# A change to a kernel

A Trainium2 kernel in raw Bass. Each change is traced through the code before it is run; then its result is given, and at the end why.

## The kernel

This version passes the check below. Lines that stand in the diff are not repeated here, as marked.

~~~python
import concourse.bass as bass
from concourse import mybir
from contextlib import ExitStack
def cond_resid_kernel(nc: bass.Bass, a, out):
    f32, f32r = mybir.dt.float32, mybir.dt.float32r
    ALU, ACT, AX = mybir.AluOpType, mybir.ActivationFunctionType, mybir.AxisListType
    B, C, L = a["x"].shape
    GROUP = a["W0"].shape[0]
    TAPS = a["W0"].shape[1] // C
    G = C // GROUP
    PH = C // GROUP
    N = L // PH
    BLK = (PH + TAPS - 1) // PH
    HALO = BLK // 2
    K = a["e0"].shape[0]
    KI = K + 1
    DMA = 16
    ODD = 2
    ctx = ExitStack()
    with ctx:
        def sb(name, shape, dt=f32):
            return ctx.enter_context(nc.sbuf_tensor(name, shape, dt))
        def sem(name):
            return ctx.enter_context(nc.semaphore(name))
        x_in = sb("x_in", [C, ODD, L])
        x_ch = sb("x_ch", [C, PH, N])
        x_ph = sb("x_ph", [C, G, N])
        x_hi = sb("x_hi", [C, G, N + 2 * HALO], f32r)
# ... lines 29 to 40 stand in the diff
        mix = [sb(f"mix{l}", [C, B, KI]) for l in range(2)]
# ... lines 42 to 58 stand in the diff
        side = sb("side", [C, 1])
        cw = [sb(f"cw{l}", [C, C]) for l in range(2)]
        w0 = [sb(f"w0_{l}", [C, C]) for l in range(2)]
        w1 = [sb(f"w1_{l}", [C, C]) for l in range(2)]
        w2 = [sb(f"w2_{l}", [C, K]) for l in range(2)]
        b0 = [sb(f"b0_{l}", [C, 1]) for l in range(2)]
        b1 = [sb(f"b1_{l}", [C, 1]) for l in range(2)]
        b2 = [sb(f"b2_{l}", [1, K]) for l in range(2)]
        bias_k = [sb(f"bias_k{l}", [K, C]) for l in range(2)]
        h1 = [sb(f"h1_{l}", [C, B]) for l in range(2)]
        h2 = [sb(f"h2_{l}", [C, B]) for l in range(2)]
        top = [sb(f"top{l}", [B, 1]) for l in range(2)]
        total = [sb(f"total{l}", [B, 1]) for l in range(2)]
        share = [sb(f"share{l}", [B, 1]) for l in range(2)]
        att = [sb(f"att{l}", [B, KI]) for l in range(2)]
# ... lines 74 to 84 stand in the diff
        ident_ready = sem("identity_ready")
        h1_done = sem("hidden1_in_psum")
        h1_ready = sem("hidden1_in_sbuf")
        h2_done = sem("hidden2_in_psum")
        h2_ready = sem("hidden2_in_sbuf")
        score_done = sem("scores_in_psum")
        top_ready = sem("score_maximum_negated")
        exp_ready = sem("exponentials_ready")
        share_ready = sem("one_over_their_sum")
        att_ready = sem("attention_ready")
        diag_ready = sem("attention_on_diagonal")
        att_t_done = sem("attention_transposed_in_psum")
        att_t_ready = sem("attention_transposed_in_sbuf")
        mix_done = sem("mix_third_in_psum")
        mix_copied = sem("mix_third_in_sbuf")
        bias_l_done = sem("layer_bias_in_psum")
        bias_l_ready = sem("layer_bias_in_sbuf")
        ctx_done = sem("context_in_psum")
        ctx_ready = sem("context_bias_in_sbuf")
        masks_ready = sem("spread_and_group_masks")
        bias4_g_ready = sem("bias4_masked_by_group")
        bias4_done = sem("bias4_in_psum")
        bias4_all = sem("bias4_in_sbuf")
        eye_ready = sem("identity_expert_written")
        band_zeroed = sem("band_zeroed")
        band_ready = sem("band_with_residual")
        w_hi_ready = sem("conv_weights_high")
# ... lines 112 to 133 stand in the diff
        x4_moved = sem("x4_moved_to_channel_rows")
        x_joined = sem("x_out_phases_joined")
        x_stored = [sem(f"x_stored{n}") for n in range(ODD)]
        SETUP_LOADS = [(cond_t, a["cond_t"]), (side, a["side"])]
        for l in range(2):
            SETUP_LOADS += [(w0[l], a[f"w0_{l}"]), (w1[l], a[f"w1_{l}"]), (w2[l], a[f"w2_{l}"]),
                            (b0[l], a[f"b0_{l}"]), (b1[l], a[f"b1_{l}"]), (b2[l], a[f"b2_{l}"]),
                            (cw[l], a[f"cw{l}"]), (bias_k[l], a[f"bias_k{l}"])]
        EXPERT_LOADS = 2
        ALL_ZEROED = 2 + 4 * 2
        THIRDS = 3
        THIRD = B * KI // THIRDS
        ALL_LOADED = DMA * (len(SETUP_LOADS) + EXPERT_LOADS)
        def wait(eng, s, value):
            if not (isinstance(value, int) and value <= 0):
                eng.wait_ge(s, value)
        block = ctx.enter_context(nc.Block())
        @block.sync
        def _(sp):
            def load(b, slot):
                sp.dma_start(x_in[:, slot, :], a["x"][b, :, :]).then_inc(x_loaded[slot], DMA)
            def move_x(b):
                for g in range(G):
                    sp.dma_start(x_ph[:, g, :], x_ch[GROUP * g:GROUP * (g + 1), :, :]
                                 ).then_inc(x_moved, DMA)
            def move_x1(b, g):
                sp.wait_ge(x1_ready, G * b + g + 1)
                sp.dma_start(x1_ch[GROUP * g:GROUP * (g + 1), :, :], x1_ph[:, g, :]
                             ).then_inc(x1_moved, DMA)
            def move_x4(b):
                wait(sp, x_joined, b)
                for g in range(G):
                    sp.wait_ge(x4_ready, G * b + g + 1)
                    sp.dma_start(x4_ch[GROUP * g:GROUP * (g + 1), :, :],
# ... lines 168 to 174 stand in the diff
                if whole or b + 3 < B:
                    load(b + 3, (slot + 3) % ODD)
                for g in range(1, G):
                    move_x1(b, g)
                if whole or b >= 1:
                    move_x4(b - 1)
                if whole or b >= 2:
                    store(b - 2, slot)
            def place_taps(l):
# ... lines 184 to 190 stand in the diff
                        sp.dma_start(band[l][rows, ms[0]:ms[-1] + 1, q, :, :],
                                     w[:, first:first + PH * (len(ms) - 1) + 1:PH, :, :]
                                     ).then_inc(taps_placed[l], DMA)
# ... lines 194 to 200 stand in the diff
            for b in range(2):
                step(b, b, whole=False)
            with sp.Fori(1, (B - 4) // 2) as i:
                for odd in range(ODD):
# ... lines 205 to 210 stand in the diff
            store(B - 1, 1)
            for slot in range(ODD):
                sp.wait_ge(x_stored[slot], DMA * B // ODD)
        @block.gpsimd
        def _(pool):
            pool.memset(ident[:, :], 0.0).then_inc(zeroed, 1)
            pool.memset(ones[:, :], 1.0).then_inc(zeroed, 1)
            for h in (x_hi, x_lo, x3_hi, x3_lo):
                for edge in (h[:, :, 0:HALO], h[:, :, N + HALO:N + 2 * HALO]):
                    pool.memset(edge.bitcast(f32), 0.0).then_inc(zeroed, 1)
            for l in range(2):
                pool.memset(band[l][:, :, :, :, :], 0.0).then_inc(band_zeroed, 1)
            pool.wait_ge(zeroed, ALL_ZEROED)
            pool.affine_select(out=ident[:, :], in_=ident[:, :], compare_op=ALU.not_equal, fill=1.0,
                               base=0, pattern=[[-1, C]], channel_multiplier=1
# ... lines 226 to 243 stand in the diff
                nc.scalar.activation(h1[l][:, :], bank[l][:, 0:B], ACT.Gelu, bias=b0[l][:, :]
                                     ).then_inc(h1_ready, 1)
            for l in range(2):
# ... lines 247 to 252 stand in the diff
                                     accum_out=total[l][:, :]).then_inc(exp_ready, 1)
            def join(b, slot, turn):
                act.wait_ge(x4_moved, DMA * G * (b + 1))
                wait(act, x_stored[slot], DMA * turn)
                nc.scalar.copy(x_out[:, slot, :].rearrange("c (n p) -> c p n", p=PH), x4_ch[:, :, :]
                               ).then_inc(x_joined, 1)
            def evacuate_x1(b):
# ... lines 260 to 296 stand in the diff
            dve.wait_ge(ident_ready, 1)
            nc.vector.tensor_reduce(in_rank[:, :], ident[:, :].rearrange("p (g c) -> p c g", g=G),
                                    AX.X, ALU.add).then_inc(masks_ready, 1)
# ... lines 300 to 308 stand in the diff
            for l in range(2):
                nc.vector.tensor_copy(expert[l][:, K, :], ident[:, :]).then_inc(eye_ready, 1)
                nc.vector.memset(att[l][:, K:KI], 1.0).then_inc(eye_ready, 1)
            dve.wait_ge(s_in, ALL_LOADED)
            for l, to in enumerate((bias1, bias4_ch)):
                dve.wait_ge(ctx_done, l + 1)
                nc.vector.tensor_scalar(to[:, :], bank[6 + l][:, 0:B], side[:, :], None, ALU.add
                                        ).then_inc(ctx_ready, 1)
            dve.wait_ge(ctx_ready, 2)
# ... lines 318 to 342 stand in the diff
                    whole = band[l][:, m, :, :, :].rearrange("r q g o -> r g o q")
                    hi, lo = (w[l][:, m, :, :].rearrange("r g (o q) -> r g o q", q=PH)
                              for w in (w_hi, w_lo))
                    nc.vector.tensor_copy(hi, whole).then_inc(w_hi_ready, 1)
# ... lines 347 to 358 stand in the diff
                dve.wait_ge(share_ready, l + 1)
                nc.vector.tensor_scalar(att[l][:, 0:K], att[l][:, 0:K], share[l][:, :], None, ALU.mult
                                        ).then_inc(att_ready, 1)
                dve.wait_ge(att_ready, l + 1)
                dve.wait_ge(eye_ready, 4)
                nc.vector.tensor_tensor(att_diag[l].rearrange("p (b k) -> p b k", k=KI),
                                        att[l][:, :].unsqueeze(1).broadcast_to([B, B, KI]),
                                        ident[0:B, 0:B].unsqueeze(2).broadcast_to([B, B, KI]), ALU.mult
                                        ).then_inc(diag_ready, 1)
            for l in range(2):
                dve.wait_ge(att_t_done, l + 1)
                nc.vector.tensor_copy(att_t[l][:, :], bank[l][0:K, 0:B]).then_inc(att_t_ready, 1)
            for l in range(2):
                for n in range(THIRDS):
                    dve.wait_ge(mix_done, THIRDS * l + n + 1)
                    nc.vector.tensor_copy(
                        mix[l][:, :, :].rearrange("p b k -> p (b k)")[:, n * THIRD:(n + 1) * THIRD],
                        bank[2 + n][:, 0:THIRD]).then_inc(mix_copied, 1)
            for l in range(2):
                dve.wait_ge(bias_l_done, l + 1)
                nc.vector.tensor_copy(bias_l[l][:, :], bank[l][:, 0:B]).then_inc(bias_l_ready, 1)
            dve.wait_ge(bias4_done, 1)
            nc.vector.tensor_copy(bias4[:, :, :].rearrange("p g b -> p (g b)"), bank[7][:, 0:G * B]
                                  ).then_inc(bias4_all, 1)
            dve.wait_ge(mix_copied, 2 * THIRDS)
            dve.wait_ge(bias4_all, 1)
            dve.wait_ge(bias_l_ready, 2)
            def mix_experts(b, l):
                wait(dve, mix_ready, 2 * b + l)
                nc.vector.tensor_tensor(weighted[:, :, :], expert[l][:, :, :],
                                        mix[l][:, b, :].unsqueeze(2).broadcast_to([C, KI, C]),
                                        ALU.mult).then_inc(weighted_ready, 1)
# ... lines 391 to 438 stand in the diff
            for l in range(2):
                nc.tensor.matmul(bank[l][:, 0:B], w0[l][:, :], cond_t[:, :], start=True, stop=True
                                 ).then_inc(h1_done, 1)
            for l in range(2):
                nc.tensor.matmul(bank[6 + l][:, 0:B], cw[l][:, :], cond_t[:, :], start=True, stop=True
                                 ).then_inc(ctx_done, 1)
            for l in range(2):
                pe.wait_ge(h1_ready, l + 1)
                nc.tensor.matmul(bank[2 + l][:, 0:B], w1[l][:, :], h1[l][:, :], start=True, stop=True
                                 ).then_inc(h2_done, 1)
            pe.wait_ge(ident_ready, 1)
            for l in range(2):
                pe.wait_ge(h2_ready, l + 1)
                nc.tensor.matmul(bank[4 + l][0:B, 0:K], h2[l][:, :], w2[l][:, :], start=True, stop=False)
# ... lines 453 to 459 stand in the diff
            for l in range(2):
                pe.wait_ge(h1_ready, l + 1)
                pe.wait_ge(att_ready, l + 1)
                nc.tensor.transpose(bank[l][0:K, 0:B], att[l][:, 0:K], ident[0:B, 0:B]
                                    ).then_inc(att_t_done, 1)
            for l in range(2):
                pe.wait_ge(diag_ready, l + 1)
                for n in range(THIRDS):
                    if l == 0:
                        pe.wait_ge(exp_ready, 2)
                    else:
                        pe.wait_ge(mix_copied, n + 1)
                    nc.tensor.matmul(bank[2 + n][:, 0:THIRD], ones[0:B, :],
                                     att_diag[l][:, n * THIRD:(n + 1) * THIRD], start=True, stop=True
                                     ).then_inc(mix_done, 1)
            for l in range(2):
                pe.wait_ge(att_t_ready, l + 1)
                nc.tensor.matmul(bank[l][:, 0:B], bias_k[l][:, :], att_t[l][:, :], start=True,
                                 stop=True).then_inc(bias_l_done, 1)
# ... lines 479 to 494 stand in the diff
                    elif isinstance(b, int) and b == 1:
                        pe.wait_ge(x1_ready, g + 3)
                    elif not isinstance(b, int) or b >= 2:
                        pe.wait_ge(x4_ready, G * (b - 2) + g + 3)
# ... lines 499 to 508 stand in the diff
                        pe.wait_ge(x4_ready, G * (b - 1) + g + 3)
                    else:
                        pe.wait_ge(x1_ready, G * (b + 1) + g + 3)
# ... lines 512 to 537 stand in the diff
                conv1(b)
                if not isinstance(b, int) or b >= 1:
                    conv4(b - 1)
                middle(b)
            pe.wait_ge(w_lo_ready, BLK)
            step(0)
            pe.wait_ge(w_lo_ready, 2 * BLK)
            step(1)
            with pe.Fori(2, B) as b:
                step(b)
            conv4(B - 1, after_x4=True)
def kernel(**inputs):
    import numpy as np
    import concourse.bacc as bacc
    from concourse.bass_utils import run_bass_kernel_spmd
    def grouped(w):
        out_c, in_c, k = w.shape
        return w.reshape(out_c // in_c, in_c, in_c, k).transpose(2, 3, 0, 1).reshape(in_c, -1)
    v = {n: np.asarray(x) for n, x in inputs.items()}
    laid = {
        "x": v["x"], "cond_t": v["cond_128"].T, "side": v["fside_S_0"][:, None],
        "W0": grouped(v["L0_cond_weight"]), "W1": grouped(v["L3_cond_weight"]),
        "cw0": v["L0_cond_c_weight"].T, "cw1": v["L3_cond_c_weight"].T,
        "e0": v["L1_cond_weight"][..., 0], "e1": v["L2_cond_weight"][..., 0].transpose(0, 2, 1),
    }
    for l in range(2):
        n = f"L{l + 1}_cond_"
        laid |= {f"w0_{l}": v[n + "W0"], f"w1_{l}": v[n + "W1"], f"w2_{l}": v[n + "W2"],
                 f"b0_{l}": v[n + "b0"][:, None], f"b1_{l}": v[n + "b1"][:, None],
                 f"b2_{l}": v[n + "b2"][None, :], f"bias_k{l}": v[n + "bias_k"]}
    nc = bacc.Bacc("TRN2", target_bir_lowering=False, num_devices=1)
    arrays, args = {}, {}
    for name, x in laid.items():
        x = np.ascontiguousarray(x)
        arrays[f"in_{name}"] = x
        args[name] = nc.dram_tensor(f"in_{name}", x.shape, mybir.dt.from_np(x.dtype),
                                    kind="ExternalInput").ap()
    out = nc.dram_tensor("out", v["x"].shape, mybir.dt.from_np(v["x"].dtype),
                         kind="ExternalOutput").ap()
    cond_resid_kernel(nc, args, out)
    return run_bass_kernel_spmd(nc, [arrays], core_ids=[0]).results[0]["out"]
~~~

## The check

Each version is built for the chip and then run in the instruction-level simulator with its race detector on. The run must end, and the outputs must be finite and agree with the reference within bounds. A version can fail by a data race, a semaphore race, a deadlock, NaN or inf, wrong values, a read of memory that it has not written, or a refusal by the build. The simulator fills memory that was never written with NaN and refuses most reads of bytes that still belong to an earlier tile. The race detector takes semaphore waits and drains, with what follows from them, as order. Queue order serves between TensorE's matmuls and transposes, except in the row-tile case below; on another engine it does not order a compute instruction's write after an earlier compute instruction's read, whatever the distance. It also counts as data races, when nothing orders them, two engines on one PSUM bank and 32-partition quadrant, reads included; two matmuls from different row tiles of one tiling mode into one bank and quadrant; and two Pool instructions in which different Q7 cores both read or both write the same 16 partitions, the cores being counted from each operand's start partition. A wait on an engine's compute instruction covers its earlier compute instructions. Most reads of SBUF or PSUM bytes last written under another tensor's name are refused, padding included.

## Change 1, to the kernel above

~~~diff
--- before.py
+++ after.py
@@ -29,12 +29,17 @@
         x_lo = sb("x_lo", [C, G, N + 2 * HALO], f32r)
         x1_ph = sb("x1_ph", [C, G, N])
         x1_ch = sb("x1_ch", [C, PH, N])
+        x1_hi = sb("x1_hi", [C, PH, N], f32r)
+        x1_lo = sb("x1_lo", [C, PH, N], f32r)
+        x3_ch = sb("x3_ch", [C, PH, N])
+        x3_ph = sb("x3_ph", [C, G, N])
         x3_hi = sb("x3_hi", [C, G, N + 2 * HALO], f32r)
         x3_lo = sb("x3_lo", [C, G, N + 2 * HALO], f32r)
         x4_ph = sb("x4_ph", [C, G, N])
         x4_ch = sb("x4_ch", [C, PH, N])
         x_out = sb("x_out", [C, ODD, L])
-        band = [sb(f"band{l}", [C, BLK, PH, G, GROUP]) for l in range(2)]
+        band = [x_out[:, l, 0:BLK * PH * C].rearrange("r (m q g o) -> r m q g o", m=BLK, q=PH, g=G)
+                for l in range(2)]
         w_hi = [sb(f"w_hi{l}", [C, BLK, G, C], f32r) for l in range(2)]
         w_lo = [sb(f"w_lo{l}", [C, BLK, G, C], f32r) for l in range(2)]
         expert = [sb(f"expert{l}", [C, KI, C]) for l in range(2)]
@@ -42,17 +47,17 @@
         weighted = sb("weighted", [C, KI, C])
         mixed = [sb(f"mixed{l}", [C, C]) for l in range(2)]
         m_t = sb("m_t", [C, C])
+        m_hi = sb("m_hi", [C, C], f32r)
+        m_lo = sb("m_lo", [C, C], f32r)
         bias1 = sb("bias1", [C, B])
         bias_l = [sb(f"bias_l{l}", [C, B]) for l in range(2)]
         bias4_ch = sb("bias4_ch", [C, B])
         bias4 = sb("bias4", [C, G, B])
-        vec_g = sb("vec_g", [C, G])
-        bias3_now = sb("bias3_now", [C, G])
+        bias3_now = sb("bias3_now", [C, 1])
         bias4_now = sb("bias4_now", [C, G])
         ident = sb("ident", [C, C])
         ones = sb("ones", [C, C])
         in_rank = sb("in_rank", [C, GROUP])
-        spread_qc = sb("spread_qc", [C, PH, GROUP])
         spread_cq = sb("spread_cq", [C, GROUP, PH])
         in_group = sb("in_group", [C, G])
         cond_t = sb("cond_t", [C, B])
@@ -74,11 +79,13 @@
         att_t = [sb(f"att_t{l}", [K, B]) for l in range(2)]
         att_diag = [t.rearrange("p g n -> p (g n)")[:, 0:B * KI] for t in (x1_ch[0:B, :, :], x4_ch[0:B, :, :])]
         bias4_g = x4_ph[:, 0, 0:G * B].rearrange("p (g b) -> p g b", g=G)
-        bank = [ctx.enter_context(nc.psum_tensor(f"bank{n}", [C, N], f32)) for n in range(8)]
+        pair = [ctx.enter_context(nc.psum_tensor(f"pair{n}", [C, 2, N], f32)) for n in range(2)]
+        quad = ctx.enter_context(nc.psum_tensor("quad", [C, PH, N], f32))
+        bank = [pair[0][:, 0, :], pair[0][:, 1, :], *(quad[:, n, :] for n in range(PH)),
+                pair[1][:, 0, :], pair[1][:, 1, :]]
         conv_bank = bank[0:2]
-        mid_bank = bank[2:2 + G]
-        prep = bank[6]
-        m_ps, v_ps, b_ps = prep[:, 0:C], prep[:, C:C + 1], prep[:, C + 4:C + 4 + G]
+        mid_bank = quad
+        m_ps, v_ps = bank[6][:, 0:C], bank[6][:, C:C + 1]
         s_in = sem("setup_loaded")
         taps_placed = [sem(f"conv_taps_placed{l}") for l in range(2)]
         zeroed = sem("ident_ones_halos_filled")
@@ -112,22 +119,23 @@
         w_lo_ready = sem("conv_weights_low")
         weighted_ready = sem("experts_weighted")
         x_loaded = [sem(f"x_loaded{n}") for n in range(ODD)]
-        x_cut = sem("x_cut_in_phases")
+        x_cut = sem("x_half_cut_in_phases")
         x_moved = sem("x_moved_to_phase_rows")
-        x_split = sem("x_split")
+        x_hi_ready = sem("x_high_ready")
+        x_lo_ready = sem("x_low_ready")
         conv1_done = sem("conv1_group_done")
         x1_ready = sem("x1_group_evacuated")
         x1_moved = sem("x1_moved_to_channel_rows")
         mix_ready = sem("mixed_matrices_ready")
         m_done = sem("middle_matrix_in_psum")
-        m_ready = sem("middle_matrix_in_sbuf")
+        m_ready = sem("middle_matrix_split")
         v_done = sem("middle_vector_in_psum")
-        v_ready = sem("middle_vector_masked")
-        b_done = sem("middle_bias_in_psum")
-        b_ready = sem("middle_bias_in_sbuf")
-        mid_done = sem("middle_group_done")
-        x3_hi_ready = sem("x3_high_ready")
-        x3_lo_ready = sem("x3_low_ready")
+        bias3_ready = sem("x3_bias_ready")
+        x1_split = sem("x1_phase_split")
+        mid_done = sem("middle_phase_done")
+        x3_ready = sem("x3_half_evacuated")
+        x3_moved = [sem(f"x3_group{g}_moved_to_phase_rows") for g in range(G)]
+        x3_split = sem("x3_group_split")
         bias4_ready = sem("bias4_ready")
         conv4_done = sem("conv4_group_done")
         x4_ready = sem("x4_group_evacuated")
@@ -168,7 +176,14 @@
                                  x4_ph[:, g, :]).then_inc(x4_moved, DMA)
             def store(b, slot):
                 sp.dma_start(out[b, :, :], x_out[:, slot, :]).then_inc(x_stored[slot], DMA)
+            def move_x3(b):
+                sp.wait_ge(x3_ready, 2 * b + 2)
+                for g in range(G):
+                    sp.dma_start(x3_ph[:, g, :], x3_ch[GROUP * g:GROUP * (g + 1), :, :]
+                                 ).then_inc(x3_moved[g], DMA)
             def step(b, slot, whole=True):
+                if whole or b >= 1:
+                    move_x3(b - 1)
                 move_x1(b, 0)
                 if whole or b + 1 < B:
                     move_x(b + 1)
@@ -184,7 +199,7 @@
                 sp.wait_ge(band_zeroed, l + 1)
                 w = a[f"W{l}"].rearrange("c (k g o) -> c k g o", k=TAPS, g=G)
                 for p in range(PH):
-                    rows = (slice(p, PH * (GROUP - 1) + p + 1, PH), slice(GROUP * p, GROUP * (p + 1)))[l]
+                    rows = slice(p, PH * (GROUP - 1) + p + 1, PH)
                     for q in range(PH):
                         ms = [m for m in range(BLK) if 0 <= PH * m + p - q < TAPS]
                         first = PH * ms[0] + p - q
@@ -194,7 +209,7 @@
             load(0, 0)
             load(1, 1)
             place_taps(0)
-            sp.wait_ge(x_cut, 1)
+            sp.wait_ge(x_cut, 2)
             move_x(0)
             load(2, 0)
             place_taps(1)
@@ -205,6 +220,7 @@
                     step(2 * i + odd, odd)
             for b in range(B - 4, B):
                 step(b, b % ODD, whole=False)
+            move_x3(B - 1)
             move_x4(B - 1)
             store(B - 2, 0)
             sp.wait_ge(x_joined, B)
@@ -226,18 +242,25 @@
                                ).then_inc(ident_ready, 1)
         @block.scalar
         def _(act):
-            def cut(b, slot, turn):
-                act.wait_ge(x_loaded[slot], DMA * (turn + 1))
-                wait(act, x_moved, DMA * G * b)
-                nc.scalar.copy(x_ch[:, :, :], x_in[:, slot, :].rearrange("c (n p) -> c p n", p=PH)
+            def cut(b, slot, turn, half):
+                if half == 0:
+                    act.wait_ge(x_loaded[slot], DMA * (turn + 1))
+                    wait(act, x_moved, DMA * G * b)
+                phases = slice(half * PH // 2, (half + 1) * PH // 2)
+                nc.scalar.copy(x_ch[:, phases, :],
+                               x_in[:, slot, :].rearrange("c (n p) -> c p n", p=PH)[:, phases, :]
                                ).then_inc(x_cut, 1)
+            def round_x(b):
+                act.wait_ge(x_moved, DMA * G * (b + 1))
+                wait(act, conv1_done, G * b)
+                nc.scalar.copy(x_hi[:, :, HALO:N + HALO], x_ph[:, :, :]).then_inc(x_hi_ready, 1)
             for to, of in SETUP_LOADS:
                 act.dma_start(to[:, :], of).then_inc(s_in, DMA)
             for l in range(2):
                 act.dma_start(expert[l][:, 0:K, :], a[f"e{l}"].rearrange("k r c -> r k c")
                               ).then_inc(s_in, DMA)
-            cut(0, 0, 0)
-            cut(1, 1, 0)
+            for half in range(2):
+                cut(0, 0, 0, half)
             act.wait_ge(s_in, ALL_LOADED)
             for l in range(2):
                 act.wait_ge(h1_done, l + 1)
@@ -247,6 +270,7 @@
                 act.wait_ge(h2_done, l + 1)
                 nc.scalar.activation(h2[l][:, :], bank[2 + l][:, 0:B], ACT.Gelu, bias=b1[l][:, :]
                                      ).then_inc(h2_ready, 1)
+            round_x(0)
             for l in range(2):
                 act.wait_ge(top_ready, l + 1)
                 nc.scalar.activation(att[l][:, 0:K], bank[4 + l][0:B, 0:K], ACT.Exp, bias=top[l][:, :],
@@ -260,37 +284,52 @@
                 wait(act, x1_moved, DMA * G * b)
                 for g in range(G):
                     act.wait_ge(conv1_done, G * b + g + 1)
-                    nc.scalar.copy(x1_ph[:, g, :], conv_bank[g % 2][:, :]).then_inc(x1_ready, 1)
-            def evacuate_x4(b):
-                act.wait_ge(bias4_ready, b + 1)
-                wait(act, x4_moved, DMA * G * b)
-                for g in range(G):
-                    act.wait_ge(conv4_done, G * b + g + 1)
-                    nc.scalar.activation(x4_ph[:, g, :], conv_bank[g % 2][:, :], ACT.Identity,
-                                         bias=bias4_now[:, g:g + 1]).then_inc(x4_ready, 1)
-            def round_x3(b):
-                act.wait_ge(b_ready, b + 1)
-                for g in range(G):
-                    act.wait_ge(mid_done, G * b + g + 1)
-                    nc.scalar.activation(x3_hi[:, g, HALO:N + HALO], mid_bank[g][:, :], ACT.Identity,
-                                         bias=bias3_now[:, g:g + 1]).then_inc(x3_hi_ready, 1)
+                    nc.scalar.copy(x1_ph[:, g, :], conv_bank[g % 2]).then_inc(x1_ready, 1)
+            def evacuate_x4(b, g):
+                if g == 0:
+                    act.wait_ge(bias4_ready, b + 1)
+                    wait(act, x4_moved, DMA * G * b)
+                act.wait_ge(conv4_done, G * b + g + 1)
+                nc.scalar.activation(x4_ph[:, g, :], conv_bank[g % 2], ACT.Identity,
+                                     bias=bias4_now[:, g:g + 1]).then_inc(x4_ready, 1)
+            def evacuate_x3(b):
+                act.wait_ge(bias3_ready, b + 1)
+                for half in range(2):
+                    act.wait_ge(mid_done, PH * b + PH // 2 * (half + 1))
+                    phases = slice(half * PH // 2, (half + 1) * PH // 2)
+                    nc.scalar.activation(x3_ch[:, phases, :], mid_bank[:, phases, :], ACT.Identity,
+                                         bias=bias3_now[:, :]).then_inc(x3_ready, 1)
             def step(b, slot, turn, first=False, last=False):
                 evacuate_x1(b)
+                if not (last and slot == 1):
+                    round_x(b + 1)
+                if not first:
+                    evacuate_x4(b - 1, 0)
+                    evacuate_x4(b - 1, 1)
                 if not last:
-                    cut(b + 2, slot, turn + 1)
+                    cut(b + 2, slot, turn + 1, 0)
                 if not first:
-                    evacuate_x4(b - 1)
-                round_x3(b)
+                    evacuate_x4(b - 1, 2)
+                if not last:
+                    cut(b + 2, slot, turn + 1, 1)
+                if not first:
+                    evacuate_x4(b - 1, 3)
+                evacuate_x3(b)
                 if not first:
                     join(b - 1, 1 - slot, turn - 1 + slot)
+            for half in range(2):
+                cut(1, 1, 0, half)
             for b in range(2 * ODD):
                 step(b, b % ODD, b // ODD, first=(b == 0))
+                if b == 0:
+                    act.wait_ge(w_lo_ready, 2 * BLK)
             with act.Fori(2, B // ODD - 1) as i:
                 for odd in range(ODD):
                     step(ODD * i + odd, odd, i)
             for b in range(B - ODD, B):
                 step(b, b % ODD, b // ODD, last=True)
-            evacuate_x4(B - 1)
+            for g in range(G):
+                evacuate_x4(B - 1, g)
             join(B - 1, (B - 1) % ODD, (B - 1) // ODD)
         @block.vector
         def _(dve):
@@ -300,9 +339,6 @@
             nc.vector.tensor_reduce(in_group[:, :], ident[:, :].rearrange("p (g c) -> p g c", g=G),
                                     AX.X, ALU.add).then_inc(masks_ready, 1)
             dve.wait_ge(masks_ready, 2)
-            nc.vector.tensor_copy(spread_qc[:, :, :],
-                                  in_rank[:, :].unsqueeze(1).broadcast_to([C, PH, GROUP])
-                                  ).then_inc(masks_ready, 1)
             nc.vector.tensor_copy(spread_cq[:, :, :],
                                   in_rank[:, :].unsqueeze(2).broadcast_to([C, GROUP, PH])
                                   ).then_inc(masks_ready, 1)
@@ -318,25 +354,17 @@
             nc.vector.tensor_tensor(bias4_g, bias4_ch[:, :].unsqueeze(1).broadcast_to([C, G, B]),
                                     in_group[:, :].unsqueeze(2).broadcast_to([C, G, B]), ALU.mult
                                     ).then_inc(bias4_g_ready, 1)
-            def split_x(b):
-                dve.wait_ge(x_moved, DMA * G * (b + 1))
-                wait(dve, conv1_done, G * b)
-                nc.vector.tensor_copy(x_hi[:, :, HALO:N + HALO], x_ph[:, :, :]).then_inc(x_split, 1)
-                dve.wait_ge(x_split, 2 * b + 1)
+            def low_x(b):
+                dve.wait_ge(x_hi_ready, b + 1)
                 nc.vector.tensor_tensor(x_lo[:, :, HALO:N + HALO], x_ph[:, :, :],
                                         x_hi[:, :, HALO:N + HALO].bitcast(f32), ALU.subtract
-                                        ).then_inc(x_split, 1)
+                                        ).then_inc(x_lo_ready, 1)
             def conv_weights(l):
                 dve.wait_ge(taps_placed[l], DMA * PH * PH)
-                middle = band[l][:, HALO, :, :, :]
-                if l == 0:
-                    middle = middle.rearrange("r q g o -> r g o q")
-                    same = ident[:, :].rearrange("r (o q) -> r o q", q=PH)
-                else:
-                    middle = middle.rearrange("r q g o -> r g q o")
-                    same = ident[:, :].rearrange("r (q o) -> r q o", q=PH)
+                middle = band[l][:, HALO, :, :, :].rearrange("r q g o -> r g o q")
+                same = ident[:, :].rearrange("r (o q) -> r o q", q=PH)
                 nc.vector.tensor_tensor(middle, middle,
-                                        same.unsqueeze(1).broadcast_to([C, G, *same.shape[1:]]),
+                                        same.unsqueeze(1).broadcast_to([C, G, GROUP, PH]),
                                         ALU.add).then_inc(band_ready, 1)
                 dve.wait_ge(band_ready, l + 1)
                 for m in range(BLK):
@@ -347,12 +375,12 @@
                     dve.wait_ge(w_hi_ready, BLK * l + m + 1)
                     nc.vector.tensor_tensor(lo, whole, hi.bitcast(f32), ALU.subtract
                                             ).then_inc(w_lo_ready, 1)
-            conv_weights(0)
-            split_x(0)
             for l in range(2):
                 dve.wait_ge(score_done, l + 1)
                 nc.vector.tensor_reduce(top[l][:, :], bank[4 + l][0:B, 0:K], AX.X, ALU.max, negate=True
                                         ).then_inc(top_ready, 1)
+            conv_weights(0)
+            low_x(0)
             for l in range(2):
                 dve.wait_ge(exp_ready, l + 1)
                 nc.vector.reciprocal(share[l][:, :], total[l][:, :]).then_inc(share_ready, 1)
@@ -391,48 +419,60 @@
                 dve.wait_ge(weighted_ready, 2 * b + l + 1)
                 nc.vector.tensor_reduce(mixed[l][:, :], weighted[:, :, :].rearrange("p k c -> p c k"),
                                         AX.X, ALU.add).then_inc(mix_ready, 1)
-            def copy_m(b):
+            def split_m(b):
                 dve.wait_ge(m_done, b + 1)
                 nc.vector.tensor_copy(m_t[:, :], m_ps).then_inc(m_ready, 1)
-            def mask_vector(b):
+                dve.wait_ge(m_ready, 3 * b + 1)
+                nc.vector.tensor_copy(m_hi[:, :], m_t[:, :]).then_inc(m_ready, 1)
+                dve.wait_ge(m_ready, 3 * b + 2)
+                nc.vector.tensor_tensor(m_lo[:, :], m_t[:, :], m_hi[:, :].bitcast(f32), ALU.subtract
+                                        ).then_inc(m_ready, 1)
+            def set_bias3(b):
+                wait(dve, x3_ready, 2 * b)
                 dve.wait_ge(v_done, b + 1)
-                nc.vector.scalar_tensor_tensor(vec_g[:, :], v_ps.broadcast_to([C, G]),
-                                               bias_l[1][:, bass.ds(b, 1)], in_group[:, :],
-                                               op0=ALU.add, op1=ALU.mult).then_inc(v_ready, 1)
-            def copy_bias3(b):
-                dve.wait_ge(b_done, b + 1)
-                nc.vector.tensor_copy(bias3_now[:, :], b_ps).then_inc(b_ready, 1)
+                nc.vector.tensor_scalar(bias3_now[:, :], v_ps, bias_l[1][:, bass.ds(b, 1)], None,
+                                        ALU.add).then_inc(bias3_ready, 1)
+            def split_x1(b):
+                dve.wait_ge(x1_moved, DMA * G * (b + 1))
+                for q in range(PH):
+                    nc.vector.tensor_copy(x1_hi[:, q, :], x1_ch[:, q, :]).then_inc(x1_split, 1)
+                    dve.wait_ge(x1_split, 2 * (PH * b + q) + 1)
+                    nc.vector.tensor_tensor(x1_lo[:, q, :], x1_ch[:, q, :],
+                                            x1_hi[:, q, :].bitcast(f32), ALU.subtract
+                                            ).then_inc(x1_split, 1)
+            def split_x3(b):
+                for g in range(G):
+                    dve.wait_ge(x3_moved[g], DMA * (b + 1))
+                    hi, lo = (x[:, g, HALO:N + HALO] for x in (x3_hi, x3_lo))
+                    nc.vector.tensor_copy(hi, x3_ph[:, g, :]).then_inc(x3_split, 1)
+                    dve.wait_ge(x3_split, 2 * (G * b + g) + 1)
+                    nc.vector.tensor_tensor(lo, x3_ph[:, g, :], hi.bitcast(f32), ALU.subtract
+                                            ).then_inc(x3_split, 1)
             def set_bias4(b):
                 wait(dve, x4_ready, G * b)
                 nc.vector.tensor_scalar(bias4_now[:, :], bias4[:, :, b], 0.0, None, ALU.add
                                         ).then_inc(bias4_ready, 1)
-            def low_x3(b):
-                for g in range(G):
-                    dve.wait_ge(x3_hi_ready, G * b + g + 1)
-                    nc.vector.scalar_tensor_tensor(x3_lo[:, g, HALO:N + HALO], mid_bank[g][:, :],
-                                                   bias3_now[:, g:g + 1],
-                                                   x3_hi[:, g, HALO:N + HALO].bitcast(f32),
-                                                   op0=ALU.add, op1=ALU.subtract
-                                                   ).then_inc(x3_lo_ready, 1)
-            def step(b, last=False):
-                copy_m(b)
+            def step(b, first=False, last=False):
+                split_m(b)
                 if not last:
                     mix_experts(b + 1, 0)
-                mask_vector(b)
+                if not first:
+                    split_x3(b - 1)
+                set_bias3(b)
                 if not last:
                     mix_experts(b + 1, 1)
-                copy_bias3(b)
+                split_x1(b)
                 if not last:
-                    split_x(b + 1)
+                    low_x(b + 1)
                 set_bias4(b)
-                low_x3(b)
             for l in range(2):
                 mix_experts(0, l)
             conv_weights(1)
-            step(0)
+            step(0, first=True)
             with dve.Fori(1, B - 1) as b:
                 step(b)
             step(B - 1, last=True)
+            split_x3(B - 1)
         @block.tensor
         def _(pe):
             pe.wait_ge(s_in, ALL_LOADED)
@@ -453,7 +493,7 @@
                 nc.tensor.matmul(bank[4 + l][0:B, 0:K], ones[0:1, 0:B], b2[l][:, :], start=False,
                                  stop=True).then_inc(score_done, 1)
             pe.wait_ge(bias4_g_ready, 1)
-            pe.wait_ge(masks_ready, 4)
+            pe.wait_ge(masks_ready, 3)
             nc.tensor.matmul(bank[7][:, 0:G * B], spread_cq[:, :, :].rearrange("p c q -> p (c q)"),
                              bias4_g.rearrange("p g b -> p (g b)"), start=True, stop=True
                              ).then_inc(bias4_done, 1)
@@ -479,16 +519,14 @@
             pe.wait_ge(mix_copied, 2 * THIRDS)
             pe.wait_ge(bias_l_ready, 2)
             def conv(l, g, hi, lo, done):
-                parts = ((w_hi, hi), (w_hi, lo), (w_lo, hi))
-                last = len(parts) * BLK - 1
-                for n in range(last + 1):
-                    w, x = parts[n // BLK]
-                    m = n % BLK
-                    mm = nc.tensor.matmul(conv_bank[g % 2][:, :], w[l][:, m, g, :], x[:, g, m:m + N],
-                                          start=(n == 0), stop=(n == last))
+                for m in range(BLK):
+                    for w, x in ((w_hi, hi), (w_hi, lo), (w_lo, hi)):
+                        mm = nc.tensor.matmul(conv_bank[g % 2], w[l][:, m, g, :], x[:, g, m:m + N],
+                                              start=(m == 0 and x is hi and w is w_hi),
+                                              stop=(m == BLK - 1 and w is w_lo))
                 mm.then_inc(done, 1)
             def conv1(b):
-                pe.wait_ge(x_split, 2 * b + 2)
+                pe.wait_ge(x_lo_ready, b + 1)
                 for g in range(G):
                     if g >= 2:
                         pe.wait_ge(x1_ready, G * b + g - 1)
@@ -499,10 +537,9 @@
                     conv(0, g, x_hi, x_lo, conv1_done)
                     if g == 1:
                         middle_vector(b)
-                middle_bias(b)
             def conv4(b, after_x4=False):
                 for g in range(G):
-                    pe.wait_ge(x3_lo_ready, G * b + g + 1)
+                    pe.wait_ge(x3_split, 2 * (G * b + g + 1))
                     if g >= 2:
                         pe.wait_ge(x4_ready, G * b + g - 1)
                     elif after_x4:
@@ -512,26 +549,21 @@
                     conv(1, g, x3_hi, x3_lo, conv4_done)
             def middle_matrix(b):
                 pe.wait_ge(mix_ready, 2 * b + 2)
-                wait(pe, b_ready, b)
+                wait(pe, bias3_ready, b)
                 nc.tensor.matmul(m_ps, mixed[0][:, :], mixed[1][:, :], start=True, stop=True
                                  ).then_inc(m_done, 1)
             def middle_vector(b):
-                pe.wait_ge(m_ready, b + 1)
+                pe.wait_ge(m_ready, 3 * b + 3)
                 nc.tensor.matmul(v_ps, m_t[:, :], bias1[:, bass.ds(b, 1)], start=True, stop=False)
-                nc.tensor.matmul(v_ps, mixed[1][:, :], bias_l[0][:, bass.ds(b, 1)], start=False, stop=True
-                                 ).then_inc(v_done, 1)
-            def middle_bias(b):
-                pe.wait_ge(v_ready, b + 1)
-                nc.tensor.matmul(b_ps, spread_qc[:, :, :].rearrange("p q c -> p (q c)"), vec_g[:, :],
-                                 start=True, stop=True).then_inc(b_done, 1)
+                nc.tensor.matmul(v_ps, mixed[1][:, :], bias_l[0][:, bass.ds(b, 1)], start=False,
+                                 stop=True).then_inc(v_done, 1)
             def middle(b):
-                pe.wait_ge(x1_moved, DMA * G * (b + 1))
-                for g in range(G):
-                    wait(pe, x3_lo_ready, G * (b - 1) + g + 1)
-                    for q in range(PH):
-                        mm = nc.tensor.matmul(mid_bank[g][GROUP * q:GROUP * (q + 1), :],
-                                              m_t[:, GROUP * g:GROUP * (g + 1)], x1_ch[:, q, :],
-                                              start=True, stop=True)
+                wait(pe, x3_ready, 2 * b)
+                for q in range(PH):
+                    pe.wait_ge(x1_split, 2 * (PH * b + q + 1))
+                    for m, x in ((m_hi, x1_hi), (m_hi, x1_lo), (m_lo, x1_hi)):
+                        mm = nc.tensor.matmul(mid_bank[:, q, :], m[:, :], x[:, q, :],
+                                              start=(m is m_hi and x is x1_hi), stop=(m is m_lo))
                     mm.then_inc(mid_done, 1)
             def step(b):
                 middle_matrix(b)
~~~

### Trace

1. The diff in order.
- SBUF: adds `x1_hi`, `x1_lo`, `x3_ch`, `x3_ph`, `m_hi`, `m_lo`. `band` becomes a view of `x_out`. `vec_g` and `spread_qc` go, and `bias3_now` shrinks.
- PSUM: `pair`/`quad` replace eight bank tensors, and `mid_bank` is `quad`.
- Semaphores: new x_hi/x_lo, x1_split, x3, bias3 and m_ready counts.
- SP: `move_x3`, one row slice for taps, `x_cut` wait of 2.
- Scalar: half cuts, `round_x`, split `evacuate_x4`, `evacuate_x3`, a `w_lo_ready` wait.
- Vector: one mask fewer, `low_x`, `split_m`, `set_bias3`, `split_x1`, `split_x3`, moved score maxima.
- Tensor: `masks_ready` 3, conv loop order, full-width `middle`.

2. Shapes. Four phases and four groups give C=128, GROUP=32, and a 2 KiB bank gives N=512, L=2048. The residual at `band[:, HALO]` needs TAPS//2 = 4·HALO, so TAPS=9, BLK=3, HALO=1. The band view takes 3·4·128=1536 of 2048 floats. B and K are not printed; `THIRDS = 3` suggests B=128, K=8, giving THIRD=384.

3. Does SBUF hold it? Bytes per partition, small tensors padded to 32:
- x_in 16384, x_ch+x_ph 16384, x_hi/x_lo 16448: 49216.
- Six x1/x3 buffers 49152: 98368. x3_hi/lo 16448: 114816. x4 16384: 131200. x_out 16384: 147584.
- w_hi/w_lo 24576: 172160. expert 9216, mix 9216, weighted 4608: 195200.
- mixed and m_* 2560: 197760. Bias arrays 4096, now-biases 64: 201920.
- ident, ones 1024, in_rank 128, spread_cq 512, in_group 32, cond_t 512, side 32: 204160.
- cw, w0, w1 3072, w2 64, b0/b1 128, b2 64, bias_k 1024: 208512.
- h1/h2 2048, top/total/share 192, att 128, att_t 1024: 211904.

The Trainium skill's SBUF page gives 224−16=208 KiB, 212992 bytes. It fits by about 1,000 bytes under the inferred B and K; this is a residual risk.

4. Does `join` overwrite a live band? `join(0)` is in scalar step(1). After b==0 comes `act.wait_ge(w_lo_ready, 2 * BLK)`, which is 6. Each low-weight subtraction reads `whole` last, and the vector queue had waited for taps_placed, itself after the memset. Both slots are free. `conv_weights(1)` precedes vector step(0), so the wait is reachable. All accesses use the name `x_out`.

5. PSUM: 2+4+2 banks in the same order. `evacuate_x3` reads banks 2-3 after mid_done 4b+2 while TensorE writes 4-5: different banks. The advanced-details page allows a multi-bank read. `middle(b)` waits x3_ready 2b before rewriting. Setup users of those banks are behind `mix_copied` 6 and `exp_ready` 2.

6. `x_ch` and `x_in`. SP `move_x(b+1)` has no x_cut wait. It follows `move_x1(b,0)`, which waits x1_ready 4b+1. For b=0 `cut(1)` precedes step(0); for b=1 both halves of `cut(2)` are in step(0); for middle b, `cut(b+1)` is in step(b-1). The wait covers both halves. `load(2,0)` follows x_cut 2, and `load(b+3)` reuses the slot of b+1 just cut. Half 1 inherits the waits of half 0.

7. `x_ph`, `x_hi`, `x_lo`. `round_x(b)` waits x_moved 64(b+1) and conv1_done 4b; `low_x(b)` waits x_hi_ready b+1 and inherits both. `move_x(b+1)` overwrites x_ph after x1_ready, which follows conv1(b), which waited x_lo_ready b+1. Trips: `round_x(0)` in setup, `round_x(1)` in step(0), `round_x(B-1)` in step(B-2); slot 1 of the last pair skips. Each has one `low_x`.

8. `x1_ch`. Could move_x1(b) overwrite data still being split? Its x1_ready 4b+1 follows conv1(b), after TensorE's `middle(b-1)` waited x1_split up to 8b. Ordered. `split_x1(b)` overwrites x1_hi/x1_lo after `set_bias3(b)` waited v_done b+1, which is behind middle(b-1). Counts: 8b+1 for q=0, 8b+8 for q=3; middle asks 8b+2 to 8b+8.

9. `x3_ch`: `evacuate_x3(b)` has no x3_moved wait. Does the DMA of b-1 still read? It waits bias3_ready b+1, and `set_bias3(b)` stands after `split_x3(b-1)`, which waits all four `x3_moved[g]` at 16b. Closed, trip b=1 asking 16 included. x3_ph is rewritten after x3_ready 2b+2, again behind bias3_ready b+1 and split_x3(b-1). Each g has its own semaphore, one DMA per batch.

10. `x3_hi/x3_lo`: split_x3(b-1) follows m_done b+1, behind conv4(b-2). The final split_x3(B-1) waits x3_moved 16B, from x3_ready 2B, from middle(B-1), after conv4(B-2). conv4 asks 8b+2..8b+8 of x3_split; matches.

11. `m_*`, `v_ps`: split_m(b) writes after middle_matrix(b), behind middle(b-1). Increments 3b+1..3b+3, and middle_vector waits 3b+3. middle_matrix(b) waits bias3_ready b, so v_ps of b-1 was read. mixed[1] is rewritten after set_bias3's v_done wait. bias3_now is rewritten after x3_ready 2b.

12. Values. `move_x3` places row 4c+p as for x, so band 1 takes the strided rows and the (o q) identity. Full m columns give channel rows per phase, matching the unspread bias `v + bias_l`. start falls only on (m=0, w_hi, hi) and stop on the last w_lo; same in middle.

13. Deadlock. Step b: TensorE matrix(b), conv1(b), conv4(b-1), middle(b). Vector split_m(b), split_x3(b-1), set_bias3(b), split_x1(b), low_x(b+1), set_bias4(b). conv4(b-1) needs only split_x3(b-1), fed by x3_ready 2b from the prior step. set_bias4(b) needs x4_ready 4b after conv4(b-1): available. cut(b+2) needs move_x(b+1), issued after x1_ready 4b+1. join(b-1) needs move_x4(b-1) in SP step b. The tail move_x3(B-1) feeds the last split and conv4. Setup: round_x(0) needs move_x(0), which needs x_cut 2, already issued. masks_ready now totals 3.

14. Every changed buffer has an order. The riskiest access is `evacuate_x3` on x3_ch, closed by bias3_ready following split_x3(b-1). The SBUF margin is the remaining doubt. A pass is expected.

Verdict before the run: it passes the check (chance of passing: 85 in 100).

### Result

The version passed the check.

## Why change 1 passed

A near version deadlocked:

~~~text
DeadlockException: Deadlock detected!
simulate(): machine quiescent with 17 timeline(s) still parked — deadlock:
  core 0 I-1136: parked on SemWait { wait: SyncWait { sync_type: semaphore, id: 113, ant_name: Some("attention_ready"), wait_mode: sem_ge_imm, wait_value: Some(1), wait_reg: None }, receive_overhead_ns: 29 }
  core 0 I-1563: parked on SemWait { wait: SyncWait { sync_type: semaphore, id: 96, ant_name: Some("barrier_Pool_Activation_PE_DVE_SP_gather"), wait_mode: sem_ge_imm, wait_value: Some(4), wait_reg: None }, receive_overhead_ns: 8 }
[cut]
~~~

From that version to this one (the hunks that bear on the fault; 4 others are left out):

~~~diff
--- before.py
+++ after.py
@@ -251,4 +251,8 @@
                                x_in[:, slot, :].rearrange("c (n p) -> c p n", p=PH)[:, phases, :]
                                ).then_inc(x_cut, 1)
+            def round_x(b):
+                act.wait_ge(x_moved, DMA * G * (b + 1))
+                wait(act, conv1_done, G * b)
+                nc.scalar.copy(x_hi[:, :, HALO:N + HALO], x_ph[:, :, :]).then_inc(x_hi_ready, 1)
             for to, of in SETUP_LOADS:
                 act.dma_start(to[:, :], of).then_inc(s_in, DMA)
@@ -267,4 +271,5 @@
                 nc.scalar.activation(h2[l][:, :], bank[2 + l][:, 0:B], ACT.Gelu, bias=b1[l][:, :]
                                      ).then_inc(h2_ready, 1)
+            round_x(0)
             for l in range(2):
                 act.wait_ge(top_ready, l + 1)
@@ -296,8 +300,4 @@
                     nc.scalar.activation(x3_ch[:, phases, :], mid_bank[:, phases, :], ACT.Identity,
                                          bias=bias3_now[:, :]).then_inc(x3_ready, 1)
-            def round_x(b):
-                act.wait_ge(x_moved, DMA * G * (b + 1))
-                wait(act, conv1_done, G * b)
-                nc.scalar.copy(x_hi[:, :, HALO:N + HALO], x_ph[:, :, :]).then_inc(x_hi_ready, 1)
             def step(b, slot, turn, first=False, last=False):
                 evacuate_x1(b)
@@ -318,5 +318,4 @@
                 if not first:
                     join(b - 1, 1 - slot, turn - 1 + slot)
-            round_x(0)
             for half in range(2):
                 cut(1, 1, 0, half)
@@ -377,10 +376,10 @@
                     nc.vector.tensor_tensor(lo, whole, hi.bitcast(f32), ALU.subtract
                                             ).then_inc(w_lo_ready, 1)
-            conv_weights(0)
-            low_x(0)
             for l in range(2):
                 dve.wait_ge(score_done, l + 1)
                 nc.vector.tensor_reduce(top[l][:, :], bank[4 + l][0:B, 0:K], AX.X, ALU.max, negate=True
                                         ).then_inc(top_ready, 1)
+            conv_weights(0)
+            low_x(0)
             for l in range(2):
                 dve.wait_ge(exp_ready, l + 1)
~~~

The setup could most easily have closed a cycle between the scalar and vector queues. `low_x(0)` starts with `dve.wait_ge(x_hi_ready, b + 1)`, and only `round_x(0)` gives that increment.

In the near version the vector queue had `conv_weights(0)` and `low_x(0)` ahead of the score maxima. The scalar queue had `round_x(0)` only after the exponentials, which wait at `act.wait_ge(top_ready, l + 1)`. So `low_x(0)` waited for `round_x(0)`, which waited for `top_ready`, which stood behind `low_x(0)`. No `exp_ready` could come, hence no `att_ready`. The message shows I-1136 parked on "attention_ready" at 1, likely TensorE's `pe.wait_ge(att_ready, l + 1)` before the transposes: a downstream waiter, not the cycle itself.

This version places `round_x(0)` before the `top_ready` loop, and the maxima before `low_x(0)`. Either move alone breaks this cycle by the code (not run). `round_x(0)` needs `x_moved` at 64, from `move_x(0)` after `sp.wait_ge(x_cut, 2)`. Both halves of `cut(0, 0, 0, half)` stand earlier on the scalar queue, so nothing closes back. The deciding rule is queue order with semaphore waits, read from the code; the message confirms that a deadlock occurred.

On a chip. No chip run of this version is shown, and a pass in the simulator leaves that open.

The trace in hindsight. The forecast was right. Step 13 decided progress. It covered the upstream of `round_x(0)`, but never traced `x_hi_ready` against `top_ready`, the setup cycle that the near version shows.

Step 13 is false in "conv4(b-1) needs only split_x3(b-1)": it also waits for `x1_ready` at 4b+g+3 when g is 0 or 1, and `x4_ready` at 4(b-1)+g-1 when g is 2 or 3. Those increments are reachable, so the verdict stands.

Steps 2 and 3 rested on inferred B, K and TAPS; the pass settles that the kernel fits, not the margin of about 1,000 bytes. Step 14 chose the steady-state `x3_ch` as riskiest and missed the setup order.

To carry over. When a split of work moves one half to another engine, trace the setup call as well as the loop: check that the producing call does not sit behind a wait whose increment follows the consuming call on the other queue.
